# A change to a kernel

A Trainium2 kernel in raw Bass. Each change is traced through the code before it is run; then its result is given, and at the end why.

## The inputs

From the reference program:

~~~python
kernel_name = 'mk_seq_postln_d1_jaxref_r4_234f24'
~~~

The reference program's inputs, by name, type and shape:

~~~text
L0_attn_x: float32 [8, 512, 256]
L0_attn_Wq: float32 [256, 256]
L0_attn_Wk: float32 [256, 256]
L0_attn_Wv: float32 [256, 512]
L0_attn_Wg: float32 [256, 512]
L0_attn_Wo: float32 [512, 256]
L0_attn_gn_weight: float32 [128]
L0_ffn_w_gate: int32 [768, 256]
L0_ffn_w_up: int32 [768, 256]
L0_ffn_w_down: int32 [256, 768]
~~~

## The kernel

This version passes the check below. Parts that the changes do not touch are left out, as marked.

~~~python
from contextlib import ExitStack
import numpy as np
import concourse.bass as bass
from concourse import mybir
F32 = mybir.dt.float32
F32R = mybir.dt.float32r
I32 = mybir.dt.int32
ALU = mybir.AluOpType
ACT = mybir.ActivationFunctionType
P = 128
D = 256
KD = D // P
H = 4
DK = 64
DV = 128
V = H * DV
HID = 768
HB = HID // P
SEQ = 512
TS = SEQ // P
# ... lines 21 to 26 left out
NATURAL = 2 * TS
def rope_tables():
# ... lines 29 to 36 left out
    full = full.reshape(TS, P, 2, 2 * H, DK // 2).transpose(1, 0, 2, 3, 4)
# ... lines 38 to 46 left out
def build_block(nc, xT, x, w_proj, w_o, gn, w_ffn, rope, rope_by_row, out):
    tokens = x.shape[0]
    NT = tokens // P
    NSEQ = NT // TS
    LAST = NT + DOWN_LAG + 2
    FIRST_LOOP = 3
    with ExitStack() as ctx:
# ... lines 54 to 68 left out
        state = sb("state", [P, 2, DV])
# ... lines 70 to 73 left out
        rope_sb = sb("rope_sb", [P, TS, 2, 2 * H, DK // 2])
# ... lines 75 to 92 left out
        qkT = sb("qkT", [P, 4, P])
# ... lines 94 to 139 left out
        b_state = bank("b_state")
# ... lines 141 to 144 left out
        rope_in = [sem(f"rope_in{t}") for t in range(TS)]
# ... lines 146 to 162 left out
        o_done, state_done = sem("o_done"), sem("state_done")
        state_half, state_kept = sem("state_half"), sem("state_kept")
        squared, ms_ready, rms_ready, y_ready = sem("squared"), sem("ms_ready"), sem("rms_ready"), sem("y_ready")
        yT_done, yT_high, yT_split = sem("yT_done"), sem("yT_high"), sem("yT_split")
        wo_done, z1_ready, z1_stats, z1_moments = sem("wo_done"), sem("z1_ready"), sem("z1_stats"), sem("z1_moments")
        z1_var, z1_rstd, x1_ready = sem("z1_var"), sem("z1_rstd"), sem("x1_ready")
        x1T_done, x1T_high, x1T_split = sem("x1T_done"), sem("x1T_high"), sem("x1T_split")
        x1_kept = sem("x1_kept")
        ffn_done = [sem(f"ffn_done{j}") for j in range(3)]
        silu_done = [sem(f"silu_done{j}") for j in range(3)]
        h_ready = [sem(f"h_ready{j}") for j in range(3)]
        h_high = [sem(f"h_high{j}") for j in range(3)]
        h_split = [sem(f"h_split{j}") for j in range(3)]
        down_done, z2_ready, z2_stats, z2_moments = sem("down_done"), sem("z2_ready"), sem("z2_stats"), sem("z2_moments")
        z2_var, z2_rstd, x2_ready = sem("z2_var"), sem("z2_rstd"), sem("x2_ready")
        stored = [sem(f"stored{r}") for r in range(2)]
        def half(h):
            return slice((h % 2) * DK, (h % 2 + 1) * DK)
        def head_bank(n, a):
            return b_ffn[a] if is_slot(n, 1) else b_head[a]
        def update_bank(s, t, j):
            return b_state[:, 0:2 * DV] if j == 0 else x1_bank(s, t)[:, 256:256 + 2 * DV]
        def scores_of(n, h):
            return head_bank(n, h % 2)[:, (h // 2) * P:(h // 2 + 1) * P]
        def o_of(n, h):
            return head_bank(n, h % 2)[:, 256 + (h // 2) * DV:256 + (h // 2 + 1) * DV]
        def exists(n, lo=0):
            return not isinstance(n, int) or lo <= n < NT
        def is_slot(s, n):
            return isinstance(s, int) and s == n
        def ffn_slot(s):
# ... lines 194 to 199 stand in the diff
            return isinstance(s, int) and s <= DOWN_LAG
        def natural(s):
            return isinstance(s, int) and s < NATURAL
        def q_block(t):
            return ((t + 1) // 2 % 2, 0) if t % 2 else (t // 2, 1)
        def gate_first(s, t):
            return not natural(s) and t != 1
        def has_q(s, t):
            return t % 2 == 0 or exists(s + 1)
        def qk_bank(s, t):
            return row_bank(t, 0 if natural(s) else 2)
        def v_bank(s, t):
            if not natural(s):
                return row_bank(t, 0)
            return b_ffn[1] if is_slot(s, 0) else row_bank(t, 1 if without_down(s) else 2)
        def g_bank(s, t):
            return b_ffn[0] if is_slot(s, 0) else row_bank(t, 3)
        def wo_bank(s, t):
            return b_rows[1] if is_slot(s, NT) else b_rows[0] if is_slot(s, NT + 1) else row_bank(t, 4)
        def down_bank(s, t):
            if isinstance(s, int) and s >= NT - 1:
                return b_rows[(1, 0, 1, 0, 1, 0, 1)[s - NT + 1]]
            return row_bank(t + 1, 1)
        def x1_bank(s, t):
            return b_state if isinstance(s, int) and s >= NT else b_ffn[(3 * t) % 2]
        def walk_and_drain(eng, slot, drain):
            for s in range(FIRST_LOOP * TS):
                slot(s, s // TS, s % TS, s + 2 < NT)
            with eng.Fori(FIRST_LOOP, NSEQ - 1) as q:
                for t in range(TS):
                    slot(TS * q + t, q, t, True)
            for s in range(NT - TS, NT):
                slot(s, s // TS, s % TS, s + 2 < NT)
            drain()
        def back(q, t, lag):
            d = t - lag
            return q + d // TS, d % TS
        block = ctx.enter_context(nc.Block())
        @block.sync
        def _(sp):
# ... lines 240 to 269 left out
            def slot(s, q, t):
                ring = t // 2
                pair = 2 * q + t // 2 + 2
                if natural(s) and t % 2 == 1 and not is_slot(s, 1):
                    sp.wait_ge(xT_split, s + 1)
                    load_xT(pair, ring)
                if not natural(s) and t % 2 == 0 and (not isinstance(s, int) or 2 * pair < NT):
# ... lines 277 to 279 left out
                if t % 2 == 0 and exists(m) and (not isinstance(s, int) or m + 4 < NT):
# ... lines 281 to 288 left out
            def drain():
                for s in range(NT, LAST):
                    slot(s, s // TS, s % TS)
# ... lines 292 to 295 left out
        def _(pe):
# ... lines 297 to 308 left out
            def split_product(dst, stat, mov, begun=False, more=False, last_waits=None):
                n = len(stat)
                for i in range(n):
# ... lines 312 to 314 left out
                    for j, (a, b) in enumerate(passes):
                        if last_waits and i == n - 1 and j == len(passes) - 1:
                            last_waits()
                        mm = pe.matmul(dst, a, b, start=(i == 0 and j == 0 and not begun),
                                       stop=(i == n - 1 and j == len(passes) - 1 and not more),
                                   skip_group_check=begun or more)
                return mm
            def projection_passes(dst, stat, mov, whole):
# ... lines 323 to 325 left out
                for i in range(whole):
                    a, b = passes[i]
                    pe.matmul(dst[:], a, b, start=i == 0, stop=False, skip_group_check=True)
                for c, cols in enumerate((slice(0, 256), slice(256, 512))):
                    for i in range(whole, n):
                        a, b = passes[i]
                        mm = pe.matmul(dst[:, cols], a, b[:, cols], start=c == 0 and i == 0, stop=i == n - 1,
                                       skip_group_check=True)
                return mm
            def turn_qk(s, q, t):
                if exists(s):
                    pe.wait_ge(rotated, s + 1)
                    wait_bank(s, 1, turn_stages)
                    for b in range(0 if natural(s) else 2, 4):
                        mm = pe.transpose(b_turn[:, b * P:(b + 1) * P], qk[:, t % 2, b * P:(b + 1) * P], ident[:])
                    mm.then_inc(qkT_done, 1)
            def project(s, q, t, c, done):
# ... lines 343 to 347 left out
                if c == (0 if natural(s) else 1):
                    pe.wait_ge(xT_split, s + 1)
                if is_slot(s, 0):
                    pass
                elif without_down(s):
# ... lines 353 to 356 left out
                    elif c == 1:
# ... lines 358 to 360 left out
                elif natural(s):
# ... lines 362 to 365 left out
                if is_slot(s, 0):
                    for k in range(KD):
                        pe.wait_ge(wp_high, KD * c + k + 1)
                        pe.matmul(dst[:], stat[k][0], mov[k][0], start=k == 0, stop=False, skip_group_check=True)
                        pe.matmul(dst[:], stat[k][1], mov[k][0], start=False, stop=False, skip_group_check=True)
                        pe.wait_ge(wp_split, KD * c + k + 1)
                        mm = pe.matmul(dst[:], stat[k][0], mov[k][1], start=False, stop=k == KD - 1,
                                       skip_group_check=True)
                elif is_slot(s, 1) or c == 2 and natural(s) and s <= FFN_LAG:
                    mm = split_product(dst[:], stat, mov)
                else:
                    mm = projection_passes(dst, stat, mov, (2, 0, 3)[c] if natural(s) else (None, 2, 3)[c])
                mm.then_inc(done, 1)
# ... lines 379 to 383 left out
            def keys_and_queries(s, q, t, last_waits=None):
# ... lines 385 to 390 left out
                stat = [(xT_hi[:, ring, k, at:at + P], xT_lo[:, ring, k, at:at + P]) for k in range(KD)]
                mov = [(wp_hi[:, 0, k, 256:512], wp_lo[:, 0, k, 256:512]) for k in range(KD)]
                only_k = not has_q(s, t)
                mm = split_product(dst[:, 256:512], stat, mov, last_waits=last_waits if only_k else None)
                if has_q(s, t):
                    mm = query_block(dst, *q_block(t), None if is_slot(s, NATURAL) else last_waits)
                mm.then_inc(qk_done, 1)
                if is_slot(s, NATURAL):
                    pe.wait_ge(qkT_kept, s)
                    query_block(b_turn, 0, 0, last_waits).then_inc(q_first_done, 1)
            def free_heads(s, q, t):
                n, (qn, tn) = s - 1, back(q, t, 1)
                if not exists(n):
                    return
                pe.wait_ge(qkT_kept, n + 1)
                if is_slot(n, 2):
                    pe.wait_ge(y_ready, 1)
                elif exists(n - 1) and not is_slot(n, 1):
                    pe.wait_ge(masked, n)
                    pe.wait_ge(y_ready, n)
                if not natural(n):
                    pe.wait_ge(q_rotated, s - 8 if tn % 2 else s - 7)
                if tn > 0:
                    pe.wait_ge(state_kept, states_to(qn, tn - 1))
                elif exists(n - 2):
# ... lines 416 to 423 stand in the diff
                        return qkT[half(h), h // 2]
                    return qT[half(h), tn // 2, h // 2, (tn % 2) * P:(tn % 2 + 1) * P]
                n, (qn, tn) = s - 1, back(q, t, 1)
                if exists(n):
                    if natural(s):
# ... lines 429 to 450 stand in the diff
                if exists(n):
                    pe.wait_ge(x1_ready, n + 1)
                    if isinstance(s, int) and s >= NT:
                        pe.wait_ge(state_kept, 3 * NSEQ)
                        pe.wait_ge(x1T_split, n)
                    elif ffn_slot(s - 1):
                        pe.wait_ge(h_ready[1], s - FFN_LAG)
                    else:
                        pe.wait_ge(y_ready, 2)
                    dst = x1_bank(s, t)
                    for k in range(KD):
                        mm = pe.transpose(dst[:, k * P:(k + 1) * P], x1[:, tn, k * P:(k + 1) * P], ident[:])
                    mm.then_inc(x1T_done, 1)
            def retain(s, q, t):
                n, (qn, tn) = s - 1, back(q, t, 1)
                if not exists(n):
                    return
                pe.wait_ge(masked, n + 1)
                pe.wait_ge(v_copied, n + 1)
                for h in range(H):
                    mm = pe.matmul(o_of(n, h), attn[:, h, :], v_sb[:, tn % 2, h * DV:(h + 1) * DV],
                                   start=False, stop=True, skip_group_check=True)
                mm.then_inc(o_done, 1)
# ... lines 474 to 485 stand in the diff
                                for h in (2 * pr, 2 * pr + 1):
                                    mm = pe.matmul(update_bank(s, t, j)[half(h), pr * DV:(pr + 1) * DV],
                                                   qk[half(j), tn % 2, 256 + h * DK:256 + (h + 1) * DK],
                                                   v_sb[half(j), tn % 2, h * DV:(h + 1) * DV],
                                                   start=pr == 0, stop=True, skip_group_check=True)
                    mm.then_inc(state_done, 1)
            def turn_y(s, q, t):
                n = s - 2
                if exists(n):
                    pe.wait_ge(y_ready, n + 1)
                    wait_bank(s, 0, turn_stages)
                    if is_slot(s, NATURAL):
                        pe.wait_ge(q_first_copied, 1)
                    for h in range(H):
                        mm = pe.transpose(b_turn[:, h * P:(h + 1) * P], y[:, h * P:(h + 1) * P], ident[:])
                    mm.then_inc(yT_done, 1)
            def gate_up_block(s, q, t, j, wide, last_waits=None):
                if not ffn_slot(s):
                    return
                f, ring = s - FFN_LAG, ((t - FFN_LAG) // 2) % 2
# ... lines 506 to 513 stand in the diff
                    pe.wait_ge(h_ready[j + 1], f)
                mov = [(x1T_hi[:, ring, k, :], x1T_lo[:, ring, k, :]) for k in range(KD)]
                for kind in range(2):
                    stat = [(gate_up(wf_hi, k, kind, hb), gate_up(wf_lo, k, kind, hb) if wide else None)
                            for k in range(KD)]
                    mm = split_product(dst[:, kind * 256:(kind + 1) * 256], stat, mov,
                                       last_waits=last_waits if kind == 1 else None)
                mm.then_inc(ffn_done[j], 1)
            def attention_out(s, q, t):
                n = s - 2
                if exists(n):
                    pe.wait_ge(yT_split, n + 1)
                    if is_slot(s, 2):
                        pe.wait_ge(wo_split, 1)
                    if without_down(s):
                        pe.wait_ge(rot_parts, s + 1)
                    elif is_slot(s, NT) or is_slot(s, NT + 1):
                        pe.wait_ge(z2_ready, s - DOWN_LAG)
                    else:
                        wait_bank(s, 4, first_row_stages if natural(s) else row_stages)
                    stat = [(yT_hi[:, h * P:(h + 1) * P], yT_lo[:, h * P:(h + 1) * P]) for h in range(H)]
                    mov = [(wo_hi[:, h, :], wo_lo[:, h, :]) for h in range(H)]
                    split_product(wo_bank(s, t)[:, 0:D], stat, mov).then_inc(wo_done, 1)
            def down(s, q, t, wide, parts=(0, 1, 2), free=None):
                n = s - DOWN_LAG
                if not exists(n):
# ... lines 540 to 546 left out
                for j in parts:
# ... lines 548 to 550 left out
                    mm = split_product(down_bank(s, t)[:, 0:D], stat, mov, j > 0, j < 2)
                if 2 in parts:
                    mm.then_inc(down_done, 1)
# ... lines 554 to 557 left out
            def warm(n):
                for _ in range(n):
                    pe.matmul(b_state[:], ones[:], attn[:].rearrange("p a b -> p (a b)"), start=True, stop=True)
            def first_projection(s, q, t):
                if natural(s):
# ... lines 563 to 565 left out
                if is_slot(s, 1):
                    turn_qk(0, 0, 0)
            def to_projections(s, q, t, wide):
# ... lines 569 to 571 left out
                if natural(s) and not is_slot(s, FFN_LAG + 1):
                    project(s, q, t, 1, v_done)
                elif not natural(s) and not gate_first(s, t):
                    keys_and_queries(s, q, t)
                if is_slot(s, 0):
# ... lines 577 to 581 left out
                else:
                    gate_up_block(s - 1, q1, t1, 2, wide, None if natural(s) else heads_free)
# ... lines 584 to 588 left out
            def to_outputs(s, q, t):
                if isinstance(s, int) and s <= FFN_LAG:
# ... lines 591 to 595 left out
                if not is_slot(s, 0):
                    turn_qk(s, q, t)
            def slot(s, q, t, wide):
                if is_slot(s, FFN_LAG + 1):
# ... lines 600 to 642 left out
            def rest(wide):
                for s in range(FFN_LAG + 1, FIRST_LOOP * TS):
                    slot(s, s // TS, s % TS, wide)
                with pe.Fori(FIRST_LOOP, NSEQ - 1) as q:
                    for t in range(TS):
                        slot(TS * q + t, q, t, wide)
                for s in range(NT - TS, NT):
                    slot(s, s // TS, s % TS, wide)
# ... lines 651 to 654 left out
            for s in range(FFN_LAG + 1):
                first_projection(s, s // TS, s % TS)
                to_projections(s, s // TS, s % TS, False)
                to_outputs(s, s // TS, s % TS)
            s = FFN_LAG + 1
            first_projection(s, s // TS, s % TS)
            sum_wide()
            project(s, s // TS, s % TS, 1, v_done)
# ... lines 663 to 669 left out
        def _(act):
            def split_xT(s, q, t):
# ... lines 672 to 675 left out
                act.copy(xT_hi[:, ring, :, at:at + P], xT_raw[:, ring, :, at:at + P]).then_inc(xT_high, 1)
            def keep_qk(s, q, t):
                n = s - 1
                if exists(n):
# ... lines 680 to 682 left out
                    first = 0 if natural(n) else 2
                    act.copy(qkT[:, first:4], b_turn[:, first * P:512].rearrange("p (b n) -> p b n", n=P)).then_inc(
                        qkT_kept, 1)
            def turn_quarters(dst, src, a):
                low, high = slice(a * DK, a * DK + DK // 2), slice(a * DK + DK // 2, (a + 1) * DK)
                act.copy(dst[low], src[high, 0:256])
                return act.copy(dst[high], src[low, 0:256])
            def turn_q(s, q, t, a):
                if exists(s) and has_q(s, t):
                    if a == 0:
                        act.wait_ge(q_cosines, s - NATURAL + 1)
                        if not is_slot(s, NATURAL):
# ... lines 695 to 698 left out
            def copy_first_q():
                act.wait_ge(q_first_done, 1)
                act.copy(q_first[:], b_turn[:, 0:256]).then_inc(q_first_copied, 1)
# ... lines 702 to 705 left out
            def keep_x1(s, q, t):
                n, tn = s - 4, back(q, t, 4)[1]
                if exists(n):
                    act.wait_ge(x1_ready, n + 1)
                    if is_slot(s, FFN_LAG):
# ... lines 711 to 713 left out
                    act.copy(x1_late[:, tn, :], x1[:, tn, :]).then_inc(x1_kept, 1)
            def copy_v(s, q, t):
                if exists(s):
                    act.wait_ge(v_done, s + 1)
                    if exists(s - 2):
                        act.wait_ge(o_done, s - 1)
                        act.wait_ge(state_done, states_to(*back(q, t, 2)))
                    act.copy(v_sb[:, t % 2], v_bank(s, t)[:]).then_inc(v_copied, 1)
            def split_x1T(s, q, t):
                n = s - X1T_LAG
                if exists(n):
                    ring, at = ((t - 3) // 2) % 2, ((t - 3) % 2) * P
                    act.wait_ge(x1T_done, n + 1)
                    if exists(n - 4):
                        act.wait_ge(ffn_done[2], n - 2 if (t - 3) % 2 == 0 else n - 3)
                    act.copy(x1T_hi[:, ring, :, at:at + P],
                             x1_bank(s, t)[:, 0:KD * P].rearrange("p (k n) -> p k n", k=KD)).then_inc(x1T_high, 1)
            def gate_v(s, q, t):
                if exists(s):
                    act.wait_ge(g_done, s + 1)
                    if exists(s - 2):
                        act.wait_ge(y_ready, s - 1)
                    act.activation(g_sb[:, t % 2], g_bank(s, t)[:], ACT.Silu).then_inc(g_gated, 1)
            def split_y(s, q, t):
                n = s - 2
                if exists(n):
                    act.wait_ge(yT_done, n + 1)
                    if exists(n - 1):
                        act.wait_ge(wo_done, n)
                    act.copy(yT_hi[:], b_turn[:]).then_inc(yT_high, 1)
            def mean_squares(s, q, t):
                n, tn = s - 1, back(q, t, 1)[1]
                if exists(n):
                    act.wait_ge(o_done, n + 1)
                    if exists(n - 2):
                        act.wait_ge(ms_ready, n - 1)
                    for h in range(H):
                        if h > 0 or exists(n - 1):
# ... lines 752 to 762 stand in the diff
                u, f = (3 * t + j) % 2, s - FFN_LAG
                act.wait_ge(ffn_done[j], f + 1)
                if j == 2:
                    act.wait_ge(h_ready[0], f + 1)
                elif exists(f - 1):
                    act.wait_ge(h_ready[j + 1], f)
                act.activation(act_g[:, u], b_ffn[u][:, 0:256], ACT.Silu, scale=SCALE).then_inc(silu_done[j], 1)
            def split_h(s, t, j):
                if not ffn_slot(s):
                    return
                hb, u, f = 3 * (t % 2) + j, (3 * t + j) % 2, s - FFN_LAG
                act.wait_ge(h_ready[j], f + 1)
                if exists(f - 4):
                    act.wait_ge(down_done, f - 2 if t % 2 == 0 else f - 3)
                act.copy(h_hi[:, ((t - FFN_LAG) // 2) % 2, hb], h_full[:, u]).then_inc(h_high[j], 1)
            def split_ffn(c):
                act.wait_ge(wf_in[c], 16)
                act.copy(wf_hi[:, ffn_kept(c)], wf_int[:, ffn_part(c)]).then_inc(wf_high, 1)
            def sum_low_ffn(c):
                act.wait_ge(wf_split, c + 1)
                act.activation(wf_int[:, ffn_part(c)].bitcast(F32), wf_lo[:, ffn_kept(c)].bitcast(F32), ACT.Square,
                               accum_out=wide_rows[:, c:c + 1]).then_inc(low_squared, 1)
            act.wait_ge(filled, 1)
            act.activation(silu_first[:], half_neg[:, 0:1], ACT.Silu)
            split_xT(0, 0, 0)
            split_xT(1, 0, 1)
            for c in range(3):
                for k in range(KD):
                    act.wait_ge(wp_in[KD * c + k], 16)
                    act.copy(wp_hi[:, c, k], wp_raw[:, c, k]).then_inc(wp_high, 1)
            def steady_slot(s, q, t):
                prev = (s - 1, *back(q, t, 1))
# ... lines 795 to 801 stand in the diff
                keep_x1(s, q, t)
                if is_slot(s, NATURAL):
                    split_xT(s + 2, *back(q, t, -2))
                if gate_first(s, t):
                    gate(s - 1, t - 1, 2)
                if exists(s + 3):
                    split_xT(s + 3, *back(q, t, -3))
                if not gate_first(s, t):
                    gate(s - 1, t - 1, 2)
                if is_slot(s, NATURAL):
                    copy_first_q()
                turn_q(s, q, t, 0)
                split_x1T(s, q, t)
                split_y(s, q, t)
                turn_q(s, q, t, 1)
                split_h(s - 1, t - 1, 2)
                gate_v(s, q, t)
                gate(s, t, 0)
                if is_slot(s, NATURAL):
                    turn_first_q()
            def early_slot(s, q, t):
                prev = (s - 1, *back(q, t, 1))
                if s == 0:
                    copy_v(s, q, t)
                    gate_v(s, q, t)
# ... lines 827 to 833 stand in the diff
                copy_v(s, q, t)
                if s == 1 or s == 2:
                    split_ffn(s - 1)
                if s == 4:
                    sum_low_ffn(3)
                split_x1T(s, q, t)
                split_y(s, q, t)
                if s == 2 or s == 3:
                    split_ffn(2 * s - 2)
                gate_v(s, q, t)
                if s == 4:
                    sum_low_ffn(4)
                mean_squares(s, q, t)
                if s == 2 or s == 3:
                    split_ffn(2 * s - 1)
                if s == 2 or s == 3:
                    sum_low_ffn(s - 2)
                if s == 4:
                    sum_low_ffn(5)
                    keep_x1(s, q, t)
            def first_ffn_slot(s, q, t):
                keep_qk(s, q, t)
                copy_v(s, q, t)
                gate(s - 1, t - 1, 0)
                split_xT(s + 2, *back(q, t, -2))
                gate(s - 1, t - 1, 1)
                split_h(s - 1, t - 1, 0)
                keep_x1(s, q, t)
                gate(s - 1, t - 1, 2)
                split_h(s - 1, t - 1, 1)
                split_x1T(s, q, t)
                split_y(s, q, t)
                split_h(s - 1, t - 1, 2)
                gate_v(s, q, t)
                gate(s, t, 0)
            def slot(s, q, t, ahead):
                prev = (s - 1, *back(q, t, 1))
                if not natural(s):
                    steady_slot(s, q, t)
                    return
                if s <= FFN_LAG:
                    early_slot(s, q, t)
                    return
                if s == FFN_LAG + 1:
                    first_ffn_slot(s, q, t)
# ... lines 879 to 885 stand in the diff
                split_h(s - 1, t - 1, 1)
                split_xT(s + 2, *back(q, t, -2))
                copy_v(s, q, t)
                gate(s - 1, t - 1, 2)
                split_x1T(s, q, t)
                split_y(s, q, t)
                split_h(s - 1, t - 1, 2)
                gate_v(s, q, t)
                gate(s, t, 0)
            def drain():
# ... lines 896 to 902 stand in the diff
                split_h(NT - 1, -1, 1)
                gate(NT - 1, -1, 2)
                split_x1T(*at(0))
                split_y(*at(0))
                split_h(NT - 1, -1, 2)
                keep_x1(*at(1))
                mean_squares(*at(0))
                gate(NT, 0, 0)
                split_h(NT, 0, 0)
                gate(NT, 0, 1)
                gate(NT, 0, 2)
                split_h(NT, 0, 1)
                split_y(*at(1))
                split_h(NT, 0, 2)
                gate(NT + 1, 1, 0)
                split_h(NT + 1, 1, 0)
                gate(NT + 1, 1, 1)
                split_x1T(*at(1))
                split_h(NT + 1, 1, 1)
                keep_x1(*at(2))
                gate(NT + 1, 1, 2)
                split_h(NT + 1, 1, 2)
                split_x1T(*at(2))
                keep_x1(*at(3))
                for t in (2, 3):
# ... lines 928 to 932 left out
        def _(dve):
# ... lines 934 to 960 left out
            def rotate_cos(s, q, t):
                if exists(s):
                    dve.wait_ge(qk_done, s + 1)
                    if isinstance(s, int) and s < TS:
# ... lines 965 to 975 left out
            def rotate(s, q, t):
                if exists(s):
# ... lines 978 to 980 left out
                    if exists(s - 2):
                        dve.wait_ge(qkT_done, s - 1)
                        dve.wait_ge(state_done, states_to(*back(q, t, 2)))
# ... lines 984 to 987 left out
            def rotate_k(s, q, t):
                if exists(s):
                    dve.wait_ge(qk_done, s + 1)
                    dve.wait_ge(rotated, s)
                    if not is_slot(s, NATURAL):
# ... lines 993 to 999 left out
            def rotate_q(s, q, t):
                if exists(s) and has_q(s, t):
                    pair, block = q_block(t)
                    if is_slot(s, NATURAL) or is_slot(s, NATURAL + 1):
# ... lines 1004 to 1007 left out
            def sum_k(s, q, t):
                if exists(s):
                    if has_q(s, t):
                        dve.wait_ge(k_parts, s - NATURAL + 1)
# ... lines 1012 to 1014 left out
                    dve.wait_ge(state_done, states_to(*back(q, t, 2)))
# ... lines 1016 to 1020 left out
            def finish_q(s, q, t):
                if not natural(s) and has_q(s, t):
# ... lines 1023 to 1026 left out
                    dve.wait_ge(q_parts, 1 if is_slot(s, NATURAL) else s - 6)
                    if not (isinstance(s, int) and s < NATURAL + 3):
# ... lines 1029 to 1038 left out
            def hidden(s, t, j):
                if not ffn_slot(s):
# ... lines 1041 to 1043 left out
                if j == 0 and ffn_slot(s) and not (isinstance(s, int) and s >= NT):
# ... lines 1045 to 1047 left out
                elif exists(f - 1):
# ... lines 1049 to 1059 left out
            def norm_2(s, q, t):
                n, (qn, tn) = s - DOWN_LAG - 1, back(q, t, DOWN_LAG + 1)
                r = tn % 2
                if exists(n):
                    dve.wait_ge(z2_rstd, n + 1)
                    if exists(n - 2):
                        dve.wait_ge(stored[r], 16 * (2 * qn + tn // 2))
                    dve.tensor_scalar(x2[:, r, :], z2[:, r, :], mv2[:, r, 0:1], rs2[:, r, 0:1], ALU.subtract,
                                      ALU.mult).then_inc(x2_ready, 1)
            def mask(s, q, t):
                n = s - 1
                if exists(n):
                    dve.wait_ge(scores_done, n + 1)
                    if is_slot(s, 1):
                        dve.wait_ge(consts, 1)
                    if exists(n - 1):
                        dve.wait_ge(o_done, n)
                    by_half = attn[:].rearrange("p (c a) n -> p a c n", a=2)
                    for a in range(2):
                        last = dve.tensor_tensor(by_half[:, a], head_bank(n, a)[:, 0:256].rearrange("p (c n) -> p c n", c=2),
                                                 causal[:].unsqueeze(1).broadcast_to((P, 2, P)), ALU.mult)
                    last.then_inc(masked, 1)
            def split_x1T(s, q, t):
                n = s - X1T_LAG
                if exists(n):
                    ring, at = ((t - 3) // 2) % 2, ((t - 3) % 2) * P
                    dve.wait_ge(x1T_high, n + 1)
                    dve.tensor_tensor(x1T_lo[:, ring, :, at:at + P],
                                      x1_bank(s, t)[:, 0:KD * P].rearrange("p (k n) -> p k n", k=KD),
                                      x1T_hi[:, ring, :, at:at + P].bitcast(F32), ALU.subtract).then_inc(x1T_split, 1)
            def split_y(s, q, t):
                n = s - 2
                if exists(n):
                    dve.wait_ge(yT_high, n + 1)
# ... lines 1094 to 1100 stand in the diff
                        dve.tensor_copy(flat, update_bank(s, t, 1)).then_inc(state_half, 1)
                    else:
# ... lines 1103 to 1111 stand in the diff
                if exists(n):
                    dve.wait_ge(rms_ready, n + 1)
                    dve.wait_ge(g_gated, n + 1)
                    if exists(n - 1):
                        dve.wait_ge(yT_done, n)
                    for h in range(H):
                        cols = slice(h * DV, (h + 1) * DV)
                        last = dve.scalar_tensor_tensor(y[:, cols], o_of(n, h), rms[:, tn % 2, h:h + 1],
                                                        g_sb[:, tn % 2, cols], ALU.mult, ALU.mult)
                    last.then_inc(y_ready, 1)
            def residual_1(s, q, t):
                n, (qn, tn) = s - 2, back(q, t, 2)
                if exists(n):
                    dve.wait_ge(wo_done, n + 1)
                    dve.wait_ge(x_in[tn // 2], 16 * (qn + 1))
                    if exists(n - 1):
                        dve.wait_ge(x1_ready, n)
                    dve.tensor_tensor(z1[:], wo_bank(s, t)[:, 0:D], x_sb[:, tn, :], ALU.add).then_inc(z1_ready, 1)
                    dve.wait_ge(z1_ready, n + 1)
                    dve.bn_stats(st1[:], z1[:]).then_inc(z1_stats, 1)
            def moments_1(n, waited=False):
                if exists(n):
                    if not waited:
                        dve.wait_ge(z1_stats, n + 1)
                    dve.bn_aggr(mv1[:], st1[:]).then_inc(z1_moments, 1)
            def residual_2(s, q, t):
# ... lines 1138 to 1153 left out
            def steady_slot(s, q, t):
                prev = (s - 1, *back(q, t, 1))
                norm_2(*prev)
                if is_slot(s, NATURAL + 1):
                    finish_first_q()
                norm_1(s, q, t)
                if not is_slot(s, NATURAL + 1):
                    finish_q(*prev)
                gated_output(*prev)
                hidden(s - 1, t - 1, 1)
                residual_2(*prev)
                stats_2(*prev)
# ... lines 1166 to 1169 left out
                moments_2(s - DOWN_LAG - 1, back(q, t, DOWN_LAG + 1)[1], waited=has_q(s, t))
                if not gate_first(s, t):
                    hidden(s - 1, t - 1, 2)
                mask(s, q, t)
                split_x1T(s, q, t)
                add_lower(s, q, t)
                split_y(s, q, t)
                sum_k(s, q, t)
                add_upper(s, q, t)
                if is_slot(s, NATURAL):
                    finish_q(s, q, t)
                residual_1(s, q, t)
                hidden(s, t, 0)
                moments_1(s - 2, waited=True)
            def early_slot(s, q, t):
                prev = (s - 1, *back(q, t, 1))
                if s < 3:
                    norm_1(s, q, t)
                    rotate_cos(s, q, t)
                    rotate_sin(s, q, t)
                    gated_output(*prev)
                else:
                    gated_output(*prev)
                    norm_1(s, q, t)
                    rotate_cos(s, q, t)
                    rotate_sin(s, q, t)
# ... lines 1196 to 1201 stand in the diff
                split_x1T(s, q, t)
                split_y(s, q, t)
                if s >= 3:
                    rotate(s, q, t)
                if s == 2 or s == 3:
                    split_ffn(2 * s - 3)
                    split_ffn(2 * s - 2)
                if s == 4:
                    split_ffn(5)
                residual_1(s, q, t)
                moments_1(s - 2)
            def first_ffn_slot(s, q, t):
                prev = (s - 1, *back(q, t, 1))
                tell_wide()
                gated_output(*prev)
                norm_1(s, q, t)
                rotate_cos(s, q, t)
                hidden(s - 1, t - 1, 0)
                rotate_sin(s, q, t)
                hidden(s - 1, t - 1, 1)
# ... lines 1222 to 1229 stand in the diff
            def slot(s, q, t):
                prev = (s - 1, *back(q, t, 1))
                if not natural(s):
                    steady_slot(s, q, t)
                    return
                if s <= FFN_LAG:
                    early_slot(s, q, t)
                    return
                if s == FFN_LAG + 1:
                    first_ffn_slot(s, q, t)
                    return
                norm_2(*prev)
                norm_1(s, q, t)
                rotate_cos(s, q, t)
                rotate_sin(s, q, t)
                gated_output(*prev)
                hidden(s - 1, t - 1, 1)
                residual_2(*prev)
                stats_2(*prev)
                rotate(s, q, t)
                moments_2(s - DOWN_LAG - 1, back(q, t, DOWN_LAG + 1)[1], waited=True)
# ... lines 1251 to 1257 stand in the diff
            def drain():
                at = lambda t: (NT + t, NSEQ, t)
                def sum_2(t):
                    residual_2(*at(t))
                    stats_2(*at(t))
                    moments_2(NT + t - DOWN_LAG, back(NSEQ, t, DOWN_LAG)[1])
                norm_2(*at(-1))
                norm_1(*at(0))
                gated_output(*at(-1))
                hidden(NT - 1, -1, 1)
                sum_2(-1)
                hidden(NT - 1, -1, 2)
                mask(*at(0))
                split_x1T(*at(0))
                split_y(*at(0))
                norm_2(*at(0))
                hidden(NT, 0, 0)
                residual_1(*at(0))
                gated_output(*at(0))
                hidden(NT, 0, 1)
                hidden(NT, 0, 2)
                residual_2(*at(0))
                split_y(*at(1))
                moments_1(NT - 2)
                stats_2(*at(0))
# ... lines 1283 to 1288 left out
                split_x1T(*at(1))
# ... lines 1290 to 1293 left out
                split_x1T(*at(2))
# ... lines 1295 to 1310 left out
        def _(pool):
# ... lines 1312 to 1327 left out
            def split_h(s, t, j):
                if not ffn_slot(s):
# ... lines 1330 to 1335 left out
            def rms_norm(s, q, t):
                n, tn = s - 1, back(q, t, 1)[1]
                if exists(n):
                    pool.wait_ge(squared, 4 * n + 4)
                    if exists(n - 2):
                        pool.wait_ge(y_ready, n - 1)
# ... lines 1342 to 1362 left out
            def steady_slot(s, q, t):
                prev = (s - 1, *back(q, t, 1))
                inv_std_1(*prev)
                rms_norm(*prev)
                split_h(s - 1, t - 1, 0)
                split_h(s - 1, t - 1, 1)
                if is_slot(s, NATURAL):
# ... lines 1370 to 1374 left out
            def slot(s, q, t, ahead):
                if not natural(s):
# ... lines 1377 to 1389 left out
                if is_slot(s, 0):
# ... lines 1391 to 1448 left out
~~~

## The check

Each version is built for the chip and then run in the instruction-level simulator with its race detector on. The run must end, and the outputs must be finite and agree with the reference within bounds. A version can fail by a data race, a semaphore race, a deadlock, NaN or inf, wrong values, a read of memory that it has not written, or a refusal by the build. The simulator fills memory that was never written with NaN and refuses most reads of bytes that still belong to an earlier tile. The race detector takes semaphore waits and drains, with what follows from them, as order. Queue order serves between TensorE's matmuls and transposes, except in the row-tile case below; on another engine it does not order a compute instruction's write after an earlier compute instruction's read, whatever the distance. It also counts as data races, when nothing orders them, two engines on one PSUM bank and 32-partition quadrant, reads included; two matmuls from different row tiles of one tiling mode into one bank and quadrant; and two Pool instructions in which different Q7 cores both read or both write the same 16 partitions, the cores being counted from each operand's start partition. A wait on an engine's compute instruction covers its earlier compute instructions. Most reads of SBUF or PSUM bytes last written under another tensor's name are refused, padding included.

## Change 1, to the kernel above

~~~diff
--- before.py
+++ after.py
@@ -194,6 +194,8 @@
             return not isinstance(s, int) or FFN_LAG <= s < NT + FFN_LAG
         def states_to(q, t):
             return 3 * q + min(t + 1, TS - 1)
+        def halves_to(n, q, t):
+            return states_to(q, t) - (0 if is_slot(n, 0) else 1)
         def row_bank(t, k):
             return b_rows[(5 * t + k) % 2]
         def without_down(s):
@@ -416,8 +418,10 @@
                     pe.wait_ge(state_kept, states_to(qn, tn) - 1)
                 if tn < TS - 1:
                     pe.wait_ge(v_copied, n + 1)
-                    if not natural(n):
+                    if ffn_slot(s - 1):
                         pe.wait_ge(h_ready[1], s - FFN_LAG)
+                    elif is_slot(s, 3):
+                        pe.wait_ge(y_ready, 2)
             def recall_and_score(s, q, t):
                 def q_of(n, tn, h):
                     if natural(n):
@@ -429,22 +433,14 @@
                         free_heads(s, q, t)
                     if tn > 0:
                         for h in range(H):
-                            if natural(s):
-                                pe.matmul(o_of(n, h), q_of(n, tn, h), state[half(h), h // 2],
+                            for i in range(2):
+                                pe.matmul(o_of(n, h)[half(i)], q_of(n, tn, h)[:, half(i)], state[half(h), h // 2],
                                           start=h < 2, stop=False, skip_group_check=True)
-                            else:
-                                for i in range(2):
-                                    pe.matmul(o_of(n, h)[half(i)], q_of(n, tn, h)[:, half(i)], state[half(h), h // 2],
-                                              start=h < 2, stop=False, skip_group_check=True)
                     for h in range(H):
-                        if natural(s):
-                            mm = pe.matmul(scores_of(n, h), qkT[half(h), 2 + h // 2], q_of(n, tn, h),
-                                           start=(tn == 0 and h < 2), stop=True, skip_group_check=True)
-                        else:
-                            for j in range(2):
-                                mm = pe.matmul(scores_of(n, h)[half(j)], qkT[half(h), 2 + h // 2, half(j)],
-                                               q_of(n, tn, h), start=(tn == 0 and h < 2), stop=True,
-                                               skip_group_check=True)
+                        for j in range(2):
+                            mm = pe.matmul(scores_of(n, h)[half(j)], qkT[half(h), 2 + h // 2, half(j)],
+                                           q_of(n, tn, h), start=(tn == 0 and h < 2), stop=True,
+                                           skip_group_check=True)
                     mm.then_inc(scores_done, 1)
             def turn_x1(s, q, t):
                 n, tn = s - X1T_LAG, back(q, t, X1T_LAG)[1]
@@ -474,12 +470,12 @@
             def update_state(s, q, t):
                 n, tn = s - 1, back(q, t, 1)[1]
                 if exists(n) and tn < TS - 1:
-                    if natural(n):
+                    if is_slot(n, 1):
                         for h in range(H):
                             mm = pe.matmul(b_state[half(h), (h // 2) * DV:(h // 2 + 1) * DV],
                                            qk[:, tn % 2, 256 + h * DK:256 + (h + 1) * DK],
                                            v_sb[:, tn % 2, h * DV:(h + 1) * DV],
-                                           start=(tn == 0 and h < 2), stop=tn == TS - 2, skip_group_check=True)
+                                           start=h < 2, stop=True, skip_group_check=True)
                     else:
                         for pr in range(2):
                             for j in range(2):
@@ -506,8 +502,8 @@
                 hb, dst = 3 * (t % 2) + j, b_ffn[(3 * t + j) % 2]
                 if j == 0:
                     pe.wait_ge(x1T_split, s - 3 if isinstance(s, int) and s >= NT and t % 2 else s - 2)
-                if j == 0 and not natural(s) and not (isinstance(s, int) and (s == NATURAL or s >= NT)) and t > 0:
-                    pe.wait_ge(state_half, states_to(q, t - 1) - 6)
+                if j == 0 and not (isinstance(s, int) and s >= NT) and t > 0:
+                    pe.wait_ge(state_half, halves_to(s - 1, q, t - 1))
                 if j == 2:
                     pe.wait_ge(h_ready[0], f + 1)
                 elif exists(f - 1):
@@ -752,11 +748,6 @@
                             act.wait_ge(squared, 4 * n + h)
                         act.activation(sq[:], o_of(n, h), ACT.Square, scale=float(DV) ** -0.5,
                                        accum_out=ms[:, tn % 2, h:h + 1]).then_inc(squared, 1)
-            def keep_state(s, q, t):
-                qn, tn = back(q, t, 1)
-                if exists(s - 1) and natural(s - 1) and tn < TS - 1:
-                    act.wait_ge(state_done, states_to(qn, tn))
-                    act.copy(state[:], b_state[:, 0:2 * DV].rearrange("p (c n) -> p c n", c=2)).then_inc(state_kept, 1)
             def gate(s, t, j):
                 if not ffn_slot(s):
                     return
@@ -795,7 +786,6 @@
                 mean_squares(*prev)
                 keep_qk(s, q, t)
                 copy_v(s, q, t)
-                keep_state(*prev)
                 gate(s - 1, t - 1, 1)
                 split_h(s - 1, t - 1, 0)
                 split_h(s - 1, t - 1, 1)
@@ -827,7 +817,6 @@
                     split_xT(s + 2, *back(q, t, -2))
                     return
                 keep_qk(s, q, t)
-                keep_state(*prev)
                 if s == 4:
                     sum_low_ffn(2)
                 split_xT(s + 2, *back(q, t, -2))
@@ -879,7 +868,6 @@
                     return
                 mean_squares(*prev)
                 keep_qk(s, q, t)
-                keep_state(*prev)
                 gate(s - 1, t - 1, 1)
                 split_h(s - 1, t - 1, 0)
                 keep_x1(s, q, t)
@@ -896,7 +884,6 @@
                 at = lambda t: (NT + t, NSEQ, t)
                 mean_squares(*at(-1))
                 keep_qk(*at(0))
-                keep_state(*at(-1))
                 gate(NT - 1, -1, 1)
                 split_h(NT - 1, -1, 0)
                 keep_x1(*at(0))
@@ -1094,7 +1081,7 @@
                     dve.tensor_tensor(yT_lo[:], b_turn[:], yT_hi[:].bitcast(F32), ALU.subtract).then_inc(yT_split, 1)
             def add_lower(s, q, t):
                 n, (qn, tn) = s - 1, back(q, t, 1)
-                if exists(n) and not natural(n) and tn < TS - 1:
+                if exists(n) and not is_slot(n, 1) and tn < TS - 1:
                     flat = state[:].rearrange("p c n -> p (c n)")
                     dve.wait_ge(state_done, states_to(qn, tn))
                     if tn == 0:
@@ -1103,9 +1090,12 @@
                         dve.tensor_tensor(flat, update_bank(s, t, 1), flat, ALU.add).then_inc(state_half, 1)
             def add_upper(s, q, t):
                 n, (qn, tn) = s - 1, back(q, t, 1)
-                if exists(n) and not natural(n) and tn < TS - 1:
+                if exists(n) and tn < TS - 1:
                     flat = state[:].rearrange("p c n -> p (c n)")
-                    dve.wait_ge(state_half, states_to(qn, tn) - 6)
+                    if is_slot(n, 1):
+                        dve.wait_ge(state_done, states_to(qn, tn))
+                    else:
+                        dve.wait_ge(state_half, halves_to(n, qn, tn))
                     dve.tensor_tensor(flat, update_bank(s, t, 0), flat, ALU.add).then_inc(state_kept, 1)
             def gated_output(s, q, t):
                 n, tn = s - 1, back(q, t, 1)[1]
@@ -1196,6 +1186,8 @@
                 if s < 3:
                     rotate(s, q, t)
                 mask(s, q, t)
+                add_lower(s, q, t)
+                add_upper(s, q, t)
                 if s == 1:
                     split_wo()
                     split_ffn(0)
@@ -1222,8 +1214,10 @@
                 mask(s, q, t)
                 hidden(s - 1, t - 1, 2)
                 split_x1T(s, q, t)
+                add_lower(s, q, t)
                 split_y(s, q, t)
                 rotate(s, q, t)
+                add_upper(s, q, t)
                 residual_1(s, q, t)
                 hidden(s, t, 0)
                 moments_1(s - 2, waited=True)
@@ -1251,7 +1245,9 @@
                 hidden(s - 1, t - 1, 2)
                 mask(s, q, t)
                 split_x1T(s, q, t)
+                add_lower(s, q, t)
                 split_y(s, q, t)
+                add_upper(s, q, t)
                 residual_1(s, q, t)
                 hidden(s, t, 0)
                 moments_1(s - 2, waited=True)
~~~

### Trace

1. Hunks in order.
 - `halves_to` is new: `states_to` minus 0 for n=0, else minus 1.
 - `free_heads`: the `h_ready[1]` wait is now under `ffn_slot(s - 1)`; slot 3 waits `y_ready` 2.
 - `recall_and_score`: natural slots use half-tile matmuls.
 - `update_state`: the b_state-only form stays for n=1. Other n split over b_state and `x1_bank(s, t)[:, 256:512]`.
 - `gate_up_block` j=0 waits `state_half` in natural slots too.
 - ScalarE `keep_state` and its four calls go.
 - VectorE `add_lower`/`add_upper` now serve natural n, with calls in `early_slot`, `first_ffn_slot` and `slot`.

2. Do the counts agree? For n=0, `state_done` 1, `add_lower` makes `state_half` 1, and `halves_to(0,0,0)` = 1-0 = 1. For n=1, `add_lower` is skipped and `add_upper` waits `state_done` 2. For n=2, `state_half` becomes 2 and `halves_to` = 3-1 = 2. For n=4, `states_to(1,0)` = 4 gives 3, the third increment. Steady n=8 has `states_to(2,0)` = 7, giving 6: after n=0,2,4,5,6 comes the sixth. The final group, q=NSEQ-1, follows the same rule. `state_kept` gets one increment per n with tn<3. Counts close.

3. Are the values right? At n=0 `tensor_copy(flat, update_bank(s, t, 1))` writes `state` before any read, and `add_upper` waits that half before adding b_state. At n=1 b_state holds the full 128-row contraction with `start=h < 2`. Heads 0 and 1 are in quadrants 0-1 and 2-3, so each start clears only its own half; heads 2 and 3 find clear bits and overwrite. `add_upper` adds this to `state`. At n=2 both halves restart and are added. The running sum is right, and at tn=0 the copy resets it.

4. Is `state` overwritten while TensorE still recalls from it? `add_lower` waits `state_done` for n, and `update_state(n)` follows `recall_and_score(n)` in the data chain: `masked` needs `scores_done`, `retain` needs `masked`. A wait on TensorE covers its earlier matmuls. The next recall waits `state_kept`. This closes for the VectorE writer.

5. Which b_ffn bank does each early slot use?
 - s=1, t=1: `b_ffn[(3*1) % 2]` = b_ffn[1]. That was `v_bank(0)`, read by ScalarE `copy_v(0)`; `v_copied >= 1` closes it.
 - s=2: the heads of n=1 use b_ffn[0] and b_ffn[1]. `free_heads(2)` waits `state_kept` 1, which follows `add_upper(1)` and through `state_half` 1 the lower read. Closed.
 - s=3, t=3: `(9) % 2` = 1, b_ffn[1]. The n=1 head outputs there were last read by `gated_output` for n=1, and the added `y_ready` 2 closes that. Slot 3's `gated_output(*prev)` comes first on VectorE, so this wait is no cycle.

6. Who else uses b_ffn[1] in slot 3? `X1T_LAG` is read as 3 from the ring index `(t - 3) // 2` and the `n + 1` counts (its constant line is left out). So `turn_x1(3)` has n=0 and writes `b_ffn[1][:, 0:256]`; the ScalarE and VectorE `split_x1T(3)` read those columns. The n=2 update is in columns 256:512 of the same bank, on all four quadrants. Different columns do not help: the Trainium skill's PSUM page counts collisions per bank and quadrant, two readers included.

7. How does the steady order keep the readers apart? VectorE there runs `split_x1T` first, with `dve.wait_ge(x1T_high, n + 1)`, so ScalarE's copy has finished, and only then `add_lower`. `first_ffn_slot` and natural `slot` also place `add_lower` after `split_x1T(s, q, t)`. Slots 5 to 7 therefore have that line between ScalarE's read and the update's read.

8. What does `early_slot` do at s=3? The printed order is `mask`, `add_lower`, `add_upper`, and only later `split_x1T(s, q, t)`. `add_lower(3)` waits only `state_done` 3 and then reads b_ffn[1][:, 256:512]. Earlier VectorE waits are `scores_done`, `o_done`, `rms_ready`, `g_gated` 2, `yT_done`, and the rotation and norm waits. None names `x1T_high`.

9. Can something place ScalarE's copy after `add_lower(3)`? ScalarE slot 3 runs `keep_qk` (wait on n=2's transposes), `split_xT(5)`, `copy_v` (`v_done` 4, `o_done` 2, `state_done` 2), then `split_x1T` on `x1T_done` 1. `turn_x1(3)` waits `x1_ready` 1, from `norm_1(3)`, before `mask` and `add_lower` on VectorE, and `y_ready` 2, also before. None of those follows `add_lower(3)`.

10. Could a TensorE wait in the left-out slot body carry the order? Later VectorE products such as `yT_split` 2 and `rotated` 4 come after VectorE's `split_x1T(3)`, which itself needs `turn_x1(3)`, so they cannot stand before the transpose. `state_kept` 3 is waited for in slot 4. In the opposite direction, the update would have to follow ScalarE's copy; its printed waits are `masked` 3 and `v_copied` 3, both earlier. If TensorE updates first, its transposes into b_ffn[1] also run beside VectorE's `add_lower`; if it transposes first, its update writes run beside ScalarE's copy. Either order leaves an unordered pair by the printed lines.

11. Remaining places. `h_ready[1] >= s - 4` at s=5 asks for block 1 of slot 4, whose bank (3*0+1)%2=1 is slot 5's update bank; that is the right block. Its TensorE position is left out, but block 2 stands in `to_projections`. `gate_up_block` j=0 waits for `state_half`, covering the lower read before it reuses the bank. The half-tile recalls share row tile `half(h)` per head with different column tiles; heads with different row tiles go to different head banks, h % 2. The split update likewise puts row tile j in its own bank. These close.

12. The counts, sums and tile placement hold. The weak place is slot 3: ScalarE's `split_x1T` copy, and TensorE's transposes, against VectorE's moved read in b_ffn[1]. The expected first failure is a PSUM bank race there; the left-out TensorE order is the residual doubt.

Verdict before the run: it fails with a data race (chance of passing: 14 in 100).

### Result

The version failed with a data race.

~~~text
PsumBankConflict: PSUM bank conflict (core 0): DVE READ(b_ffn1) and the earlier PE WRITE(b_ffn1) both use PSUM bank 7, partitions 0-31, and nothing orders them: the earlier instruction is PE instruction #187 and engine DVE is only synchronized with PE instructions through #185.
Prior Instruction I-481 :  PE Matmult out=[dt.float32@b_ffn1_set+128:[[512, 128], [1, 128]]] in=[dt.float32@ident_set:[[128, 128], [1, 128]], dt.float32@x1_set+128:[[1024, 128], [1, 128]]] start_tensor_calc=True stop_tensor_calc=True is_transpose=True tile_size=(128, 128) tile_position=(0, 0)  update:S[x1T_done]++1
Current Instruction I-7158 : DVE TensorTensor wait:S[state_done]>=3 out=[dt.float32@state_set:[[256, 128], [1, 256]]] in=[dt.float32@b_ffn1_set+256:[[512, 128], [1, 256]], dt.float32@state_set:[[256, 128], [1, 256]]] op=AluOpType.add  update:S[state_half]++1
~~~

## Trying a fix

Step 8 found it: in `early_slot` the `state_half` read, whose `state_done` 3 wait reaches PE #185, precedes VectorE's `split_x1T`, so transpose #187 into bank 7 is unordered. The repair must put both adds behind that call's `x1T_high` wait, as the other slots do.

~~~diff
--- before.py
+++ after.py
@@ -1187,10 +1187,10 @@
                     rotate(s, q, t)
                 mask(s, q, t)
-                add_lower(s, q, t)
-                add_upper(s, q, t)
                 if s == 1:
                     split_wo()
                     split_ffn(0)
                 split_x1T(s, q, t)
+                add_lower(s, q, t)
+                add_upper(s, q, t)
                 split_y(s, q, t)
                 if s >= 3:
~~~

`x1T_high` 1 covers the transposes and ScalarE's copy, so the read of `b_ffn1` follows both. PE #185 before #187 shows the update stands ahead of the transposes, which orders its writes against that copy too. No count moves. The adds now come later, but `state_kept` is first needed in the next slot's `free_heads`, so a cycle is unlikely. The remaining risk is a race in slots 5 to 7 that the first one hid. Chance of passing: 77 in 100.

The patched version passed the check.

The pass confirms that the pair is gone and that slots 5 to 7 hid no further race the check can see; the patched version was not run on a chip. It cures the fault, since `x1T_high` orders both the transposes and ScalarE's copy before the read. In slot 1, where `split_x1T` does nothing, the adds now also stand behind `split_wo` and `split_ffn(0)`, which gives up their earlier place. No other printed slot needs mending.

## Why change 1 failed

The check counts a PSUM conflict by bank and quadrant, so disjoint columns of `b_ffn1` give no protection, and here, as the message puts it, nothing orders the two engines' accesses. Before change 1 natural slots had no `add_lower`, and their state update stayed in `b_state`.

By the Trainium skill's PSUM page, a TensorE write that overlaps a VectorE read on one bank and quadrant raises `PSUM_COLLISION`, disjoint columns included, so a chip would be harmed whenever the two overlap (not run).

The trace in hindsight. The forecast was right. Step 8 decided it, with steps 6 and 10. Step 10's first branch, "If TensorE updates first, its transposes into b_ffn[1] also run beside VectorE's `add_lower`", is the reported pair, and the message settles that this is the order issued. Step 10 calls `masked` 3 and `v_copied` 3 the update's printed waits, but `update_state` prints no wait: both are printed in `retain`, and `v_copied` also in `free_heads`. Step 4 leans on the same link: its chain ends at `retain` and does not reach `update_state`. Its conclusion holds by another printed line, since `mask` waits for `scores_done` `n + 1` and stands before both adds on VectorE in every slot variant that calls them. Steps 6 and 10 touched left-out lines (`X1T_LAG`, the TensorE slot body); the message confirms the order and a transpose of `x1` in that bank. The patched version supports the closings in steps 2, 5 and 11 under the simulator only. ScalarE's copy beside `add_lower`, also named in steps 9 and 12, is ordered in the patched version through the same wait.

To carry over. When an accumulator is moved into spare columns of a PSUM bank that other engines already use, check in every slot variant that waits order its new writes and reads against each access by another engine to that bank and quadrant. Compare the call order in the early slots with that in the steady ones.
